# Ordering of the GpSimd zero-fills in the count-matrix block of a four-layer GNN kernel

A Trainium2 kernel in raw Bass, reviewed for correctness before it was run.

## The reference

~~~python
import numpy as np
import jax
import jax.numpy as jnp
def _softmax(x, axis=-1):
    return jax.nn.softmax(x, axis=axis)
def _gelu(x):
    return jax.nn.gelu(x, approximate=True)
def _silu(x):
    return jax.nn.silu(x)
def _sigmoid(x):
    return jax.nn.sigmoid(x)
def _layernorm(x, axis=-1, eps=1e-05):
    m = jnp.mean(x, axis=axis, keepdims=True)
    v = jnp.var(x, axis=axis, keepdims=True)
    return (x - m) / jnp.sqrt(v + eps)
def _scatter_add(tgt, idx, src, axis=0):
    return tgt.at[idx].add(src)
def _segment_sum(src, seg, n):
    return jax.ops.segment_sum(src, seg, n)
kernel_name = 'mk_gnn_resnorm_d4_gnn_r32_c1c59d'
def setup_inputs(seed: int=0):
    np.random.seed(seed)
    _w = jnp.asarray
    def _rec_inputs():
        import jax
        import jax.numpy as jnp
        _gk = jax.random.key(seed)
        x = -0.000202 + 1 * jax.random.normal(jax.random.fold_in(_gk, 1), (3125, 64), jnp.float32)
        _s = jax.random.randint(jax.random.fold_in(_gk, 2), (25000,), 0, 3125, jnp.int32)
        _d = jax.random.randint(jax.random.fold_in(_gk, 3), (25000,), 0, 3125, jnp.int32)
        _loop = jnp.arange(3125, dtype=jnp.int32)
        src = jnp.concatenate([_s, _d, _loop])
        dst = jnp.concatenate([_d, _s, _loop])
        _o = jnp.argsort(dst, stable=True)
        src = src[_o]
        dst = dst[_o]
        edge_weight = jax.random.uniform(jax.random.fold_in(_gk, 13), (53125,), jnp.float32, 0.0, 1)
        edge_weight1 = jax.random.uniform(jax.random.fold_in(_gk, 14), (53125, 1), jnp.float32, 0.0, 0.999999)
        node_vec1 = 0.0014194 + 1.00024 * jax.random.normal(jax.random.fold_in(_gk, 15), (3125, 1), jnp.float32)
        return (x, src, dst, edge_weight, edge_weight1, node_vec1)
    x, src, dst, edge_weight, edge_weight1, node_vec1 = _rec_inputs()
    def _L0_gnn_setup():
        import jax, jax.numpy as jnp
        import numpy as np
        N_NODES = 3125
        N_EDGES = 50000
        IN_CH = 64
        HID_CH = 64
        def _gcn_layer(x, src, dst, W, b, num_nodes):
            h = x @ W
            msgs = h[src]
            agg = jax.ops.segment_sum(msgs, dst, num_segments=num_nodes)
            return agg + b
        key = jax.random.key(seed)
        k1, k2, k3, k4, k5, k6 = jax.random.split(key, 6)
        v0 = jax.random.normal(k1, (N_NODES, IN_CH), dtype=jnp.float32)
        edge_index = jax.random.randint(k2, (2, N_EDGES), 0, N_NODES, dtype=jnp.int64)
        W1 = jax.random.normal(k3, (IN_CH, HID_CH), dtype=jnp.float32) / np.sqrt(IN_CH)
        b1 = jnp.zeros((HID_CH,), dtype=jnp.float32)
        W2 = jax.random.normal(k4, (HID_CH, HID_CH), dtype=jnp.float32) / np.sqrt(HID_CH)
        b2 = jnp.zeros((HID_CH,), dtype=jnp.float32)
        return {'v0': v0, 'edge_index': edge_index, 'W1': W1, 'b1': b1, 'W2': W2, 'b2': b2}
    _L0_gnn_all = _L0_gnn_setup()
    _L0_gnn_in = {k: v for k, v in _L0_gnn_all.items() if k in ('W1', 'b1', 'W2', 'b2')}
    del _L0_gnn_all
    def _L1_gnn_setup():
        import jax, jax.numpy as jnp
        import numpy as np
        N_NODES = 50000
        N_EDGES = 25000
        NODE_NF = 64
        HIDDEN_NF = 128
        def _linear_params(key, fan_in, fan_out):
            kw, kb = jax.random.split(key)
            bound = 1.0 / np.sqrt(fan_in)
            W = jax.random.uniform(kw, (fan_in, fan_out), minval=-bound, maxval=bound, dtype=jnp.float32)
            b = jax.random.uniform(kb, (fan_out,), minval=-bound, maxval=bound, dtype=jnp.float32)
            return (W, b)
        key = jax.random.key(seed)
        ks = jax.random.split(key, 8)
        h = jax.random.normal(ks[0], (N_NODES, NODE_NF), dtype=jnp.float32)
        row = jax.random.randint(ks[1], (N_EDGES,), 0, N_NODES)
        col = jax.random.randint(ks[2], (N_EDGES,), 0, N_NODES)
        dist = jax.random.uniform(ks[3], (N_EDGES, 1), dtype=jnp.float32)
        eW1, eb1 = _linear_params(ks[4], 2 * NODE_NF + 1, HIDDEN_NF)
        eW2, eb2 = _linear_params(ks[5], HIDDEN_NF, HIDDEN_NF)
        nW1, nb1 = _linear_params(ks[6], HIDDEN_NF + NODE_NF, HIDDEN_NF)
        nW2, nb2 = _linear_params(ks[7], HIDDEN_NF, NODE_NF)
        return {'h': h, 'row': row, 'col': col, 'dist': dist, 'eW1': eW1, 'eb1': eb1, 'eW2': eW2, 'eb2': eb2, 'nW1': nW1, 'nb1': nb1, 'nW2': nW2, 'nb2': nb2}
    _L1_gnn_all = _L1_gnn_setup()
    _L1_gnn_in = {k: v for k, v in _L1_gnn_all.items() if k in ('eW1', 'eb1', 'eW2', 'eb2', 'nW1', 'nb1', 'nW2', 'nb2')}
    del _L1_gnn_all
    def _L2_gnn_setup():
        import jax, jax.numpy as jnp
        import numpy as np
        N = 50000
        E = 50000
        IN_DIM = 64
        OUT_DIM = 64
        key = jax.random.key(seed)
        ks = jax.random.split(key, 8)
        mu = jax.random.normal(ks[0], (N, IN_DIM), dtype=jnp.float32)
        x = jax.random.normal(ks[1], (N, 1), dtype=jnp.float32)
        edge_index = jax.random.randint(ks[2], (2, E), 0, N, dtype=jnp.int64)
        edge_w = jax.random.uniform(ks[3], (E,), dtype=jnp.float32)
        W1 = jax.random.normal(ks[4], (OUT_DIM, 1), dtype=jnp.float32) * (1.0 / 1.0)
        W2 = jax.random.normal(ks[5], (OUT_DIM, 1), dtype=jnp.float32) * (1.0 / 1.0)
        W3 = jax.random.normal(ks[6], (OUT_DIM, IN_DIM), dtype=jnp.float32) * (1.0 / np.sqrt(IN_DIM))
        W4 = jax.random.normal(ks[7], (OUT_DIM, 3 * OUT_DIM), dtype=jnp.float32) * (1.0 / np.sqrt(3 * OUT_DIM))
        return {'mu': mu, 'x': x, 'edge_index': edge_index, 'edge_w': edge_w, 'W1': W1, 'W2': W2, 'W3': W3, 'W4': W4}
    _L2_gnn_all = _L2_gnn_setup()
    _L2_gnn_in = {k: v for k, v in _L2_gnn_all.items() if k in ('W1', 'W2', 'W3', 'W4')}
    del _L2_gnn_all
    def _L3_gnn_setup():
        import jax, jax.numpy as jnp
        import numpy as np
        N = 3125
        E = 50000
        DIN = 64
        DOUT = 64
        K = 10
        T = 1.0
        key = jax.random.key(seed)
        k1, k2, k3 = jax.random.split(key, 3)
        x = jax.random.normal(k1, (N, DIN), dtype=jnp.float32)
        W = jax.random.normal(k2, (K + 1, DIN, DOUT), dtype=jnp.float32) / np.sqrt(DIN).astype(np.float32)
        bias = jnp.zeros((DOUT,), dtype=jnp.float32)
        edge_index = jax.random.randint(k3, (2, E), 0, N, dtype=jnp.int32)
        return {'x': x, 'W': W, 'bias': bias, 'edge_index': edge_index, 'num_nodes': N}
    _L3_gnn_all = _L3_gnn_setup()
    _L3_gnn_in = {k: v for k, v in _L3_gnn_all.items() if k in ('W', 'bias')}
    del _L3_gnn_all
    return {'x': x, 'src': src, 'dst': dst, 'edge_weight': edge_weight, 'edge_weight1': edge_weight1, 'node_vec1': node_vec1, 'L0_gnn_W1': _L0_gnn_in['W1'], 'L0_gnn_b1': _L0_gnn_in['b1'], 'L0_gnn_W2': _L0_gnn_in['W2'], 'L0_gnn_b2': _L0_gnn_in['b2'], 'L1_gnn_eW1': _L1_gnn_in['eW1'], 'L1_gnn_eb1': _L1_gnn_in['eb1'], 'L1_gnn_eW2': _L1_gnn_in['eW2'], 'L1_gnn_eb2': _L1_gnn_in['eb2'], 'L1_gnn_nW1': _L1_gnn_in['nW1'], 'L1_gnn_nb1': _L1_gnn_in['nb1'], 'L1_gnn_nW2': _L1_gnn_in['nW2'], 'L1_gnn_nb2': _L1_gnn_in['nb2'], 'L2_gnn_W1': _L2_gnn_in['W1'], 'L2_gnn_W2': _L2_gnn_in['W2'], 'L2_gnn_W3': _L2_gnn_in['W3'], 'L2_gnn_W4': _L2_gnn_in['W4'], 'L3_gnn_W': _L3_gnn_in['W'], 'L3_gnn_bias': _L3_gnn_in['bias']}
def reference(x, src, dst, edge_weight, edge_weight1, node_vec1, L0_gnn_W1, L0_gnn_b1, L0_gnn_W2, L0_gnn_b2, L1_gnn_eW1, L1_gnn_eb1, L1_gnn_eW2, L1_gnn_eb2, L1_gnn_nW1, L1_gnn_nb1, L1_gnn_nW2, L1_gnn_nb2, L2_gnn_W1, L2_gnn_W2, L2_gnn_W3, L2_gnn_W4, L3_gnn_W, L3_gnn_bias):
    import jax
    import jax.numpy as jnp
    def _L0_gnn_ref(v0, edge_index, W1, b1, W2, b2):
        import jax, jax.numpy as jnp
        import numpy as np
        N_NODES = 3125
        N_EDGES = 50000
        IN_CH = 64
        HID_CH = 64
        def _gcn_layer(x, src, dst, W, b, num_nodes):
            h = x @ W
            msgs = h[src]
            agg = jax.ops.segment_sum(msgs, dst, num_segments=num_nodes)
            return agg + b
        src, dst = (edge_index[0], edge_index[1])
        n = v0.shape[0]
        x = jax.nn.relu(_gcn_layer(v0, src, dst, W1, b1, n))
        return _gcn_layer(x, src, dst, W2, b2, n)
    def _L1_gnn_ref(h, row, col, dist, eW1, eb1, eW2, eb2, nW1, nb1, nW2, nb2):
        import jax, jax.numpy as jnp
        import numpy as np
        N_NODES = 50000
        N_EDGES = 25000
        NODE_NF = 64
        HIDDEN_NF = 128
        def _linear_params(key, fan_in, fan_out):
            kw, kb = jax.random.split(key)
            bound = 1.0 / np.sqrt(fan_in)
            W = jax.random.uniform(kw, (fan_in, fan_out), minval=-bound, maxval=bound, dtype=jnp.float32)
            b = jax.random.uniform(kb, (fan_out,), minval=-bound, maxval=bound, dtype=jnp.float32)
            return (W, b)
        edge_in = jnp.concatenate([h[row], h[col], dist], axis=1)
        e = jax.nn.silu(edge_in @ eW1 + eb1)
        e = jax.nn.silu(e @ eW2 + eb2)
        agg = jax.ops.segment_sum(e, row, num_segments=h.shape[0])
        node_in = jnp.concatenate([h, agg], axis=1)
        out = jax.nn.silu(node_in @ nW1 + nb1) @ nW2 + nb2
        return out
    def _L2_gnn_ref(mu, x, edge_index, edge_w, W1, W2, W3, W4):
        import jax, jax.numpy as jnp
        import numpy as np
        N = 50000
        E = 50000
        IN_DIM = 64
        OUT_DIM = 64
        relu = jax.nn.relu
        n_nodes = mu.shape[0]
        h_x = relu(x @ W1.T)
        h_e = relu(edge_w[:, None] @ W2.T)
        h_mu = relu(mu @ W3.T)
        dst = edge_index[1]
        src = edge_index[0]
        cat_feat = jnp.concatenate([h_x[dst], h_e, h_mu[dst]], axis=1)
        agg = jax.ops.segment_sum(cat_feat, src, num_segments=n_nodes)
        agg = relu(agg @ W4.T)
        return relu(h_x + h_mu + agg)
    def _L3_gnn_ref(x, W, bias, edge_index, num_nodes):
        import jax, jax.numpy as jnp
        import numpy as np
        N = 3125
        E = 50000
        DIN = 64
        DOUT = 64
        K = 10
        T = 1.0
        row, col = (edge_index[0], edge_index[1])
        ones = jnp.ones((edge_index.shape[1],), dtype=x.dtype)
        deg = jax.ops.segment_sum(ones, row, num_segments=num_nodes)
        dinv = jnp.where(deg > 0, 1.0 / jnp.sqrt(jnp.where(deg > 0, deg, 1.0)), 0.0)
        norm = dinv[row] * dinv[col]
        def L_apply(h):
            msg = norm[:, None] * h[col]
            return h - jax.ops.segment_sum(msg, row, num_segments=num_nodes)
        out = jnp.zeros((num_nodes, W.shape[2]), dtype=x.dtype)
        h_k = x
        inv_f = 1.0
        for k in range(K + 1):
            out = out + h_k @ W[k] * inv_f
            if k < K:
                h_k = -T * L_apply(h_k)
                inv_f = inv_f / (k + 1)
        return out + bias
    edge_index = jnp.stack([src, dst])
    x = _layernorm(x + _L0_gnn_ref(x, edge_index, L0_gnn_W1, L0_gnn_b1, L0_gnn_W2, L0_gnn_b2), axis=-1)
    x = _layernorm(x + _L1_gnn_ref(x, src, dst, edge_weight1, L1_gnn_eW1, L1_gnn_eb1, L1_gnn_eW2, L1_gnn_eb2, L1_gnn_nW1, L1_gnn_nb1, L1_gnn_nW2, L1_gnn_nb2), axis=-1)
    x = _layernorm(x + _L2_gnn_ref(x, node_vec1, edge_index, edge_weight, L2_gnn_W1, L2_gnn_W2, L2_gnn_W3, L2_gnn_W4), axis=-1)
    x = _layernorm(x + _L3_gnn_ref(x, L3_gnn_W, L3_gnn_bias, edge_index, 3125), axis=-1)
    return x
_drawn_inputs = setup_inputs
def setup_inputs(seed=0):
    import zlib
    import numpy as np
    out = dict(_drawn_inputs(seed))
    spreads = {'L0_gnn_b1': (0.0, 0.384), 'L0_gnn_b2': (0.0, 2.0), 'L3_gnn_bias': (0.0, 0.1)}
    factors = {'edge_weight1': 64.0, 'L1_gnn_eb1': 3.528, 'L1_gnn_nb1': 5.923}
    for name, (base, spread) in spreads.items():
        noise = np.random.default_rng([zlib.crc32(name.encode()), seed]).standard_normal(out[name].shape)
        drawn = base * np.exp(spread * noise) if base else spread * noise
        out[name] = jnp.asarray(drawn.astype(out[name].dtype))
    for name, factor in factors.items():
        out[name] = (out[name] * factor).astype(out[name].dtype)
    return out
~~~

## The kernel before

This version failed with a data race:

~~~text
RaceCondition: Serialization hazard (Pool instruction with Q7 core 4 writing SBUF partitions 64-79 then Pool instruction with Q7 core 0 writing SBUF partitions 64-79): the earlier instruction is Pool instruction #34 and engine Pool is only synchronized with Pool instructions through #31 when the current instruction issues; two Q7 cores both reading, or both writing, the same 16 SBUF partitions at the same time can corrupt data and hang the Pool engine (seen on trn2 hardware). Make the Pool engine wait for the earlier instruction's completion before it issues the current one.
Earlier instruction:
I-1174 :  PL Memset out=[dt.bfloat16@panel1_set+3125:[[3128, 125], [1, 3]]] mode=Const constant=0 
Current instruction:
I-1175 :  PL Memset out=[dt.float32@L0_W1_set+4096:[[64, 61], [1, 64]]] mode=Const constant=0 
~~~

Parts that the change does not touch are left out, as marked.

~~~python
import math
import numpy as np
import concourse.bass as bass
from concourse import mybir
from contextlib import ExitStack, contextmanager
F32, BF16, I32 = mybir.dt.float32, mybir.dt.bfloat16, mybir.dt.int32
ALU = mybir.AluOpType
ACT = mybir.ActivationFunctionType
X = mybir.AxisListType.X
P = 128
V, E, D, H = 3125, 53125, 64, 128
NB = 25
B = V // NB
CH = E // B
W = 18
WIN = P * W
CAP = P
NC = NB + 1
NT = NB * NC
MW = 3128
KMAX = 10
REC = 8
DUP = 4
WP = 7
GROUPS = [list(range(g, min(g + 4, NC))) for g in range(0, NC, 4)]
EPS = 1e-5
HEAD = 16
SPAN = 112
# ... lines 29 to 49 left out
def place_edges(nc, a, c, t):
    with ExitStack() as s:
        sb = lambda n, sh, d: s.enter_context(nc.sbuf_tensor(n, sh, d))
        sem = lambda n: s.enter_context(nc.semaphore(n))
# ... lines 54 to 64 left out
        ps_cnt = s.enter_context(nc.psum_tensor("ps_cnt", [P, 512], F32))
        ps_rank = [s.enter_context(nc.psum_tensor(f"ps_rank{i}", [P, 512], F32)) for i in range(2)]
        ps_slot = [s.enter_context(nc.psum_tensor(f"ps_slot{i}", [P, 512], F32)) for i in range(2)]
        dst_in, counted, start_sum, start_ready = map(sem, ("dst_in", "counted", "start_sum", "start_ready"))
        edges_in, pool_edges_in, weights_in, consts = map(sem, ("edges_in", "pool_edges_in", "weights_in", "consts"))
        HALF = (NB + 1) // 2
# ... lines 71 to 76 left out
        with nc.Block() as block:
# ... lines 78 to 87 left out
            @block.gpsimd
            def _(pool):
                nc.gpsimd.memset(c.ones[:], 1.0)
                nc.gpsimd.memset(c.ones_bf[:], 1.0)
# ... lines 92 to 102 left out
                nc.gpsimd.iota(iotac[:], [[1, NC], [0, DUP]], base=1, channel_multiplier=0,
                               allow_small_or_imprecise_dtypes=True).then_inc(consts, 1)
                pool.wait_ge(consts, 1)
                nc.gpsimd.affine_select(out=c.ident[:], in_=c.ones[:], compare_op=ALU.is_equal, fill=0.0, base=0,
                                        pattern=[[-1, P]], channel_multiplier=1)
                nc.gpsimd.affine_select(out=c.ident_bf[:], in_=c.ones_bf[:], compare_op=ALU.is_equal, fill=0.0,
                                        base=0, pattern=[[-1, P]], channel_multiplier=1)
                nc.gpsimd.affine_select(out=upto[:], in_=c.ones_bf[:], compare_op=ALU.is_ge, fill=0.0, base=0,
                                        pattern=[[1, P]], channel_multiplier=-1).then_inc(consts, 1)
                pool.wait_ge(start_ready, 1)
                load_windows(pool, ew, a["edges"], 18, NB, pool_edges_in)
                pool.wait_ge(pool_edges_in, 16 * (NB - 18))
            @block.vector
            def _(dve):
# ... lines 117 to 155 left out
        SET = 5
        with nc.Block() as block:
# ... lines 158 to 248 left out
            @block.gpsimd
            def _(pool):
                pool.wait_ge(cast, 2)
                for i in range(2):
                    nc.gpsimd.tensor_tensor(w_rest[i][:], ww[:, :, :, i], rec[:, :, :, 2 + 3 * i], ALU.subtract
                                            ).then_inc(cut, 1)
                pool.wait_ge(cast, 4)
                for i in range(2):
                    nc.gpsimd.tensor_tensor(rec[:, :, :, 4 + 3 * i], w_rest[i][:], rec[:, :, :, 3 + 3 * i],
# ... lines 258 to 276 left out
        HOT = W // 2
        ohr = sb("ohr", [P, 2, W, P], BF16)
        away = sb("away", [P, W - HOT, P], BF16)
        ohc = sb("ohc", [P, 2, W, NC, DUP], BF16)
        rows = sb("rows", [P, 2, REC // DUP, W, NC * DUP], BF16)
        stage = sb("stage", [P, 2, W - HOT], F32)
        (stage_set, ohc_ready, dve_ready, away_ready, act_ready, win_used, slot_used) = map(sem, (
            "stage_set", "ohc_ready", "dve_part_ready", "away_ready", "act_part_ready", "win_used", "slot_used"))
        window = lambda ap, b: ap[:, bass.ds(b, 1)].rearrange("p o j t -> p (o j) t")
        with nc.Block() as block:
            @block.vector
            def _(dve):
                def body(b, k):
# ... lines 290 to 301 left out
                    for q in range(REC // DUP):
                        last = nc.vector.tensor_tensor(
                            rows[:, k, q].rearrange("p j (c t) -> p j c t", t=DUP), ohc[:, k],
                            window(rec, b)[:, :, q * DUP:(q + 1) * DUP].unsqueeze(2).broadcast_to([P, W, NC, DUP]),
                            ALU.mult)
# ... lines 307 to 309 left out
            def _(pe):
                pe.sem_inc(win_used, 2)
                def body(b, k):
# ... lines 313 to 315 left out
                    for j in range(W):
                        last = nc.tensor.matmul(ps_slot[k][:, 0:NC * REC], ohr[:, k, j, :], rows[:, k, :, j, :],
                                                start=(j == 0), stop=(j == W - 1))
                    last.then_inc(win_used, 1)
# ... lines 320 to 338 left out
                        keep_slots(b - 1, 1 - k)
                in_pairs(act, NB, body)
                keep_slots(NB - 1, 0)
def edge_tables(nc, c, t, slots, rows_d):
    with ExitStack() as s:
        sb = lambda n, sh, d: s.enter_context(nc.sbuf_tensor(n, sh, d))
        sem = lambda n: s.enter_context(nc.semaphore(n))
        minus = sb("minus", [P, NT], F32)
        row_sb = sb("row_sb", [B, NC, P], BF16)
        ps = [s.enter_context(nc.psum_tensor(f"ps_row{i}", [P, 8, P], BF16)) for i in range(4)]
        over = sb("over", [P, 5 * NB], BF16)
        tab = sb("tab", [P, 5, NC, NB], BF16)
        done, overs, tabbed, pool_tabbed, rowed, row_out, rows_out = map(sem, (
            "table_step", "overs", "tabbed", "pool_tabbed", "rowed", "row_out", "rows_out"))
        by_col = lambda ap: ap.rearrange("p (c b) -> p c b", b=NB)
        wv = lambda k: by_col(t.wparts[:, k, :])
        parts_of = slots[:].rearrange("p b (q c r) -> p q r c b", q=REC // DUP, r=DUP)
        field = [parts_of[:, r // DUP, r % DUP] for r in range(REC)]
        w = field[5:8]
        with nc.Block() as block:
            @block.vector
            def _(dve):
                v = nc.vector
                v.tensor_copy(over[:, 0:DUP * NB].rearrange("p (r b) -> p r b", b=NB), parts_of[:, 0, :, NB, :])
                v.tensor_copy(over[:, DUP * NB:], parts_of[:, 1, 0, NB, :]).then_inc(overs, 1)
                v.tensor_copy(by_col(t.src1[:]), field[0])
                v.tensor_copy(by_col(t.dst1[:]), field[1])
                v.tensor_scalar(by_col(minus[:]), w[0], 0.0, -1.0, ALU.is_lt, ALU.mult).then_inc(done, 1)
                for r in range(3):
                    v.scalar_tensor_tensor(wv(r), w[0], 0.0, w[r], ALU.is_gt, ALU.mult)
                dve.wait_ge(done, 1)
                for r in range(3):
                    v.tensor_tensor(wv(3 + r), by_col(minus[:]), w[r], ALU.mult)
            @block.gpsimd
            def _(pool):
                for f in (3, 4):
                    nc.gpsimd.tensor_copy(tab[:, f], field[f]).then_inc(pool_tabbed, 1)
                nc.gpsimd.memset(t.wparts[:, 6, :], 1.0)
            @block.tensor
            def _(pe):
                for i in range(NC):
                    if i < NB:
                        f, j = divmod(i, 5)
                        pe.wait_ge(*((tabbed, f + 1) if f < 3 else (pool_tabbed, f - 2)))
                        some = tab[:, f, 5 * j:5 * j + 5, :].rearrange("p c b -> p (c b)")
                    else:
                        pe.wait_ge(overs, 1)
                        some = over[:]
                    last = nc.tensor.transpose(ps[i // 8][0:B, i % 8, :], some, c.ident_bf[:])
                    if i % 8 == 7 or i == NC - 1:
                        last.then_inc(rowed, 1)
            @block.scalar
            def _(act):
                for f in range(3):
                    nc.scalar.copy(tab[:, f], field[f]).then_inc(tabbed, 1)
                for g in range(4):
                    n = min(8, NC - 8 * g)
                    act.wait_ge(rowed, g + 1)
                    nc.scalar.copy(row_sb[:, 8 * g:8 * g + n, :], ps[g][0:B, 0:n, :]).then_inc(row_out, 1)
            @block.sync
            def _(sp):
                blocks = rows_d.rearrange("(q c r) -> q c r", c=NC, r=P)
                main = rows_d.rearrange("(n u c r) -> u c n r", u=5, c=NC, r=P)
                sp.wait_ge(row_out, 4)
                for u in range(5):
                    sp.dma_start(main[u, 0:NB], row_sb[u * NB:(u + 1) * NB, 0:NB, :]).then_inc(rows_out, 16)
                sp.dma_start(blocks[:, NB, :], row_sb[:, NB, :]).then_inc(rows_out, 16)
                sp.wait_ge(rows_out, 16 * 6)
def l0_inputs(nc, ctx, t):
    sb = lambda n, sh, d: ctx.enter_context(nc.sbuf_tensor(f"L0_{n}", sh, d))
    sem = lambda n: ctx.enter_context(nc.semaphore(f"L0_{n}"))
    l = Bag()
    l.W1, l.W2, l.b1, l.b2 = sb("W1", [B, D], F32), sb("W2", [P, D], F32), sb("b1", [D, 1], F32), sb("b2", [B, D], F32)
    l.groups = [range(g, min(g + 6, NB)) for g in range(0, NB, 6)]
    xa = t.xa[:].rearrange("p b d -> p (b d)")
    l.xT = [xa[:, i * 6 * B:(i + 1) * 6 * B] for i in range(2)]
    l.small_in, l.x_in, l.xT_in = sem("small_in"), sem("x_in"), [sem("xT0_in"), sem("xT1_in")]
    return l
def load_xT(sp, a, l, g):
    lo, hi = l.groups[g][0] * B, (l.groups[g][-1] + 1) * B
    sp.dma_start(l.xT[g % 2][0:D, 0:hi - lo], a["xT"][:, lo:hi]).then_inc(l.xT_in[g % 2], 16)
def l1_weights(nc, ctx):
    sb = lambda n, sh, d: ctx.enter_context(nc.sbuf_tensor(f"L1_{n}", sh, d))
    w = Bag()
    w.eWa, w.eWb, w.eW2 = sb("eWa", [P, H], F32), sb("eWb", [P, H], F32), sb("eW2", [H, H], F32)
    w.nWa, w.nWb, w.nW2 = sb("nWa", [P, H], F32), sb("nWb", [H, H], F32), sb("nW2", [H, D], F32)
    w.eb1, w.nb1, w.nb2 = sb("eb1", [H, 1], F32), sb("nb1", [H, 1], F32), sb("nb2", [B, D], F32)
    w.wd, w.eb2 = sb("wd", [P, H], F32), sb("eb2", [P, H], F32)
    w.w_in = ctx.enter_context(nc.semaphore("L1_weights_in"))
    return w
def load_l1_weights(sp, a, w):
    n = "L1_gnn_"
    for out_, in_ in ((w.eWa[0:D], a[n + "eW1"][0:D]), (w.eWb[0:D], a[n + "eW1"][D:2 * D]), (w.eW2[:], a[n + "eW2"]),
                      (w.nWa[0:D], a[n + "nW1"][0:D]), (w.nWb[:], a[n + "nW1"][D:D + H]), (w.nW2[:], a[n + "nW2"]),
                      (w.eb1[:], a[n + "eb1"].rearrange("(d o) -> d o", o=1)),
                      (w.nb1[:], a[n + "nb1"].rearrange("(d o) -> d o", o=1)),
                      (w.nb2[:], a[n + "nb2"].partition_broadcast(B)),
                      (w.wd[:], a[n + "eW1"][2 * D].partition_broadcast(P)),
                      (w.eb2[:], a[n + "eb2"].partition_broadcast(P))):
        sp.dma_start(out_, in_).then_inc(w.w_in, 16)
def count_matrices(nc, a, c, t, m2_d, l0):
    with ExitStack() as s:
        sb = lambda n, sh, d: s.enter_context(nc.sbuf_tensor(n, sh, d))
        sem = lambda n: s.enter_context(nc.semaphore(n))
        pb = lambda n: s.enter_context(nc.psum_tensor(n, [P, 512], F32))
        NG, NU, EV = len(GROUPS), 3, 7
        unit_of = lambda u: range(8 * u, 8 * u + 8)
        onehot = [sb(f"onehot{i}", [P, 20, P], BF16) for i in range(2)]
        hot_of = lambda k, u: onehot[(NU * k + u) % 2]
        stage = [sb(f"codes{i}", [P, NC, 2, DUP], BF16) for i in range(2)]
        panel = [sb(f"panel{i}", [B, MW], BF16) for i in range(2)]
        ring = [s.enter_context(nc.psum_tensor(f"ps_count{i}", [P, 2, 512], F32)) for i in range(3)]
        WS, XS = pb("ps_w"), pb("ps_extra")
        in_ring = lambda n: ring[n % 3][0:B, :, 0:4 * B].rearrange("p h (c n) -> p h c n", n=B)
        stored = [sem("panel0_stored"), sem("panel1_stored")]
        padded, staged, hot_ready, counted, moved, added, wdone = map(sem, (
            "padded", "codes_staged", "onehots_ready", "counted", "blocks_moved", "extras_added", "w_summed"))
        src1 = t.src1[:].rearrange("p (c b) -> p c b", b=NB)
        dst1 = t.dst1[:].rearrange("p (c b) -> p c b", b=NB)
        wparts = t.wparts[:].rearrange("p k (c b) -> p k c b", b=NB)
        with nc.Block() as block:
            @block.gpsimd
            def _(pool):
                nc.gpsimd.memset(t.mat[0:B, :, V:MW], 0.0)
                for k in range(2):
                    nc.gpsimd.memset(panel[k][:, V:MW], 0.0)
                for rows in (l0.W1[D:B], l0.W2[D:P], l0.xT[0][D:B], l0.xT[1][D:B]):
                    last = nc.gpsimd.memset(rows, 0.0)
                last.then_inc(padded, 1)
            @block.vector
            def _(dve):
                def add_extras(b, k):
                    dve.wait_ge(moved, EV * b + EV)
                    v = panel[k][:, bass.ds(b * B, B)]
                    nc.vector.tensor_tensor(v, v, XS[0:B, 2 * B:3 * B], ALU.add)
                    m = t.mat[0:B, bass.ds(b, 1), bass.ds(b * B, B)].rearrange("p o n -> p (o n)")
                    nc.vector.tensor_tensor(m, m, XS[0:B, 3 * B:4 * B], ALU.add).then_inc(added, 1)
                def stage_codes(b, k):
                    if not (isinstance(b, int) and b == 0):
                        dve.wait_ge(hot_ready, NG * (b - 1))
                    for e, codes in enumerate((src1, dst1)):
                        last = nc.vector.tensor_copy(
                            stage[k][:, :, e, :],
                            codes[:, :, bass.ds(b, 1)].rearrange("p c o -> p (c o)").unsqueeze(2).broadcast_to(
                                [P, NC, DUP]))
                    last.then_inc(staged, 1)
                def one_hots(k, g):
                    n, u = 2 * len(GROUPS[g]), min(g // 2, NU - 1)
                    lo = 8 * g - 16 * u
                    by4 = [P, n, P // DUP, DUP]
                    codes = stage[k][:].rearrange("p c e t -> p (c e) t")[:, 8 * g:8 * g + n, :]
                    nc.vector.tensor_tensor(
                        hot_of(k, u)[:, lo:lo + n, :].rearrange("p e (m t) -> p e m t", t=DUP),
                        c.iota1_bf[:].rearrange("p (m t) -> p m t", t=DUP).unsqueeze(1).broadcast_to(by4),
                        codes.unsqueeze(2).broadcast_to(by4), ALU.is_equal).then_inc(hot_ready, 1)
                def body(b, k):
                    dve.wait_ge(staged, b + 1)
                    for g in range(NG):
                        if g == 4:
                            dve.wait_ge(counted, EV * b + 2)
                        elif g in (0, 2) and not (isinstance(b, int) and b == 0):
                            dve.wait_ge(counted, EV * b - 3 if g == 0 else EV * b)
                        one_hots(k, g)
                        if g == 2 and not (isinstance(b, int) and b == NB - 1):
                            stage_codes(b + 1, 1 - k)
                        if g == 3 and not (isinstance(b, int) and b == 0):
                            add_extras(b - 1, 1 - k)
                stage_codes(0, 0)
                in_pairs(dve, NB, body, last=2)
                add_extras(NB - 1, 0)
                dve.wait_ge(counted, EV * NB)
                nc.vector.tensor_copy(t.wsum[:].rearrange("p b w -> p (b w)"), WS[0:B, 0:NB * WP]).then_inc(wdone, 1)
            @block.tensor
            def _(pe):
                def body(b, k):
                    start = isinstance(b, int) and b == 0
                    part = lambda n, i: ring[n % 3][:, i // 4, i % 4 * B:i % 4 * B + B]
                    def sum_weights(s1, cc, to, first=False, last=False):
                        nc.tensor.matmul(WS[:, to], s1, wparts[:, :, cc, bass.ds(b, 1)].rearrange("p w o -> p (w o)"),
                                         start=first, stop=last)
                    def room(n):
                        if n >= 3:
                            pe.wait_ge(moved, EV * b + n - 2)
                        elif not start:
                            pe.wait_ge(moved, EV * b + n - 3)
                    for u in range(NU):
                        hot = hot_of(k, u)
                        s1, d1 = (lambda i: hot[:, 2 * i, :]), (lambda i: hot[:, 2 * i + 1, :])
                        for i, cc in enumerate(unit_of(u)):
                            if i % 4 == 0:
                                pe.wait_ge(hot_ready, NG * b + cc // 4 + 1)
                            if i == 0:
                                room(2 * u)
                            last = nc.tensor.matmul(part(2 * u, i), d1(i), s1(i)[:, 0:B], start=True, stop=True)
                        last.then_inc(counted, 1)
                        room(2 * u + 1)
                        for i, cc in enumerate(unit_of(u)):
                            last = nc.tensor.matmul(part(2 * u + 1, i), s1(i), d1(i)[:, 0:B], start=True, stop=True)
                            sum_weights(s1(i), cc, slice(cc * WP, (cc + 1) * WP), start and cc == 0)
                            if i == 7:
                                last.then_inc(counted, 1)
                    pe.wait_ge(hot_ready, NG * b + NG)
                    if not start:
                        pe.wait_ge(added, b)
                    for i, cc in ((8, NB - 1), (9, NB)):
                        o = (i - 8) * 2 * B
                        nc.tensor.matmul(XS[:, o:o + B], d1(i), s1(i)[:, 0:B], start=True, stop=True)
                        sum_weights(s1(i), cc, slice(cc * WP, (cc + 1) * WP) if cc < NB else bass.ds(b * WP, WP),
                                    last=(cc == NB and isinstance(b, int) and b == NB - 1))
                        last = nc.tensor.matmul(XS[:, o + B:o + 2 * B], s1(i), d1(i)[:, 0:B], start=True, stop=True)
                    last.then_inc(counted, 1)
                in_pairs(pe, NB, body, last=2)
            @block.scalar
            def _(act):
                act.wait_ge(padded, 1)
                def body(b, k):
                    start = isinstance(b, int) and b == 0
                    for u in range(NU):
                        tiles = unit_of(u)
                        act.wait_ge(counted, EV * b + 2 * u + 1)
                        if u == 0 and not start:
                            act.wait_ge(stored[k], 16 * (b - k) + 32)
                        nc.scalar.copy(panel[k][:, tiles[0] * B:(tiles[-1] + 1) * B].rearrange(
                            "p (h c n) -> p h c n", h=2, n=B), in_ring(2 * u)).then_inc(moved, 1)
                        act.wait_ge(counted, EV * b + 2 * u + 2)
                        nc.scalar.copy(t.mat[0:B, tiles[0]:tiles[-1] + 1, bass.ds(b * B, B)].rearrange(
                            "p (h c) n -> p h c n", h=2), in_ring(2 * u + 1)).then_inc(moved, 1)
                    act.wait_ge(counted, EV * b + EV)
                    nc.scalar.copy(panel[k][:, (NB - 1) * B:V], XS[0:B, 0:B])
                    nc.scalar.copy(t.mat[0:B, NB - 1, bass.ds(b * B, B)], XS[0:B, B:2 * B]).then_inc(moved, 1)
                in_pairs(act, NB, body)
            @block.sync
            def _(sp):
                sp.dma_start(l0.W1[0:D], a["L0_gnn_W1"]).then_inc(l0.small_in, 16)
                sp.dma_start(l0.W2[0:D], a["L0_gnn_W2"]).then_inc(l0.small_in, 16)
                sp.dma_start(l0.b1[:], a["L0_gnn_b1"].rearrange("(d o) -> d o", o=1)).then_inc(l0.small_in, 16)
                sp.dma_start(l0.b2[:], a["L0_gnn_b2"].partition_broadcast(B)).then_inc(l0.small_in, 16)
                sp.dma_start(t.xb[:], a["x"].rearrange("(b p) d -> p b d", p=B)).then_inc(l0.x_in, 16)
                for g in range(2):
                    load_xT(sp, a, l0, g)
                for k in range(2):
                    sp.sem_inc(stored[k], 32)
                def body(b, k):
                    sp.wait_ge(added, b + 1)
                    for to, of in spans(m2_d[bass.ds(b, 1)].rearrange("o p n -> p (o n)"), panel[k][:]):
                        sp.dma_start(to, of).then_inc(stored[k], 16)
                in_pairs(sp, NB, body)
                sp.wait_ge(stored[0], 32 * ((NB + 1) // 2) + 32)
                sp.wait_ge(stored[1], 32 * (NB // 2) + 32)
def spread(pe, nc, mat, ob, parts, ps):
    for kb in range(NB):
        last = nc.tensor.matmul(ps[:, 0:3 * D], mat[0:B, kb, ob * B:ob * B + P],
                                parts[:, kb].rearrange("p r d -> p (r d)"), start=(kb == 0), stop=(kb == NB - 1))
    return last
# ... lines 593 to 629 left out
def gcn_layers(nc, a, c, t, l0, l1):
    with ExitStack() as s:
        sb = lambda n, sh, d: s.enter_context(nc.sbuf_tensor(f"L0_{n}", sh, d))
        sem = lambda n: s.enter_context(nc.semaphore(f"L0_{n}"))
        pb = lambda n: s.enter_context(nc.psum_tensor(f"L0_{n}", [P, 512], F32))
# ... lines 635 to 646 left out
        with nc.Block() as block:
# ... lines 648 to 653 left out
            @block.gpsimd
            def _(pool):
                nc.gpsimd.memset(hT[0][D:P], 0.0).then_inc(zeroed, 1)
                nc.gpsimd.memset(hT[1][D:P], 0.0).then_inc(zeroed, 1)
# ... lines 658 to 710 left out
            def _(dve):
                S = Steps(dve, step)
# ... lines 713 to 757 left out
def edge_network(nc, a, c, t, rows_d, m2_d, w, l2):
    HOT = NC * P
    with ExitStack() as s:
        sb = lambda n, sh, d: s.enter_context(nc.sbuf_tensor(f"L1_{n}", sh, d))
        sem = lambda n: s.enter_context(nc.semaphore(f"L1_{n}"))
        pb = lambda n: s.enter_context(nc.psum_tensor(f"L1_{n}", [P, 512], F32))
# ... lines 764 to 784 left out
        o += 16 * H
        assert o <= (NB - HEAD) * MW
        e2_of = lambda k, g: e2[(0, 1, 2, 0, 1, 2, 0, 1, 2, 3, 0, 1, 2, 3)[k * len(GROUPS) + g]]
        aggs = [sb(f"aggs{i}", [H, B], F32) for i in range(2)]
# ... lines 789 to 794 left out
        rows_in, src_in = [sem("rows0_in"), sem("rows1_in")], [sem("src0_in"), sem("src1_in")]
        rows = rows_d.rearrange("(f b n) -> f b n", f=5, b=NB)
        of_block = lambda f, b: rows[f, bass.ds(b, 1)].rearrange("o n -> (o n)")
        def load_rows(sp, b, k):
            sp.dma_start(srow[k][:], of_block(0, b).partition_broadcast(P)).then_inc(src_in[k], 16)
            sp.dma_start(drow[k][0:SPAN, :], of_block(1, b).partition_broadcast(SPAN)).then_inc(rows_in[k], 16)
            sp.dma_start(drow[k][SPAN:B, :], of_block(1, b).partition_broadcast(B - SPAN)).then_inc(rows_in[k], 16)
            sp.dma_start(drow[k][B:P, :], rows[2:5, bass.ds(b, 1)].rearrange("f o n -> f (o n)")
                         ).then_inc(rows_in[k], 16)
        NG = len(GROUPS)
# ... lines 805 to 809 left out
        with nc.Block() as block:
# ... lines 811 to 818 left out
            @block.gpsimd
            def _(pool):
                nc.gpsimd.memset(l2.mix[D:P], 0.0).then_inc(mix_clear, 1)
                nc.gpsimd.memset(l2.W3T[D:P], 0.0)
                nc.gpsimd.memset(x1T[D:P], 0.0).then_inc(zeroed, 1)
                pool.wait_ge(zeroed, 1)
                nc.gpsimd.memset(x1T[0:D, NB * B:], 0.0)
            @block.tensor
# ... lines 827 to 860 left out
            def _(dve):
                S = Steps(dve, prep)
# ... lines 863 to 889 left out
        with nc.Block() as block:
            @block.sync
            def _(sp):
                def panel(i):
                    for to, of in spans(t.mat[:, bass.ds(i, 1), :].rearrange("p o n -> p (o n)"),
                                        m2_d[bass.ds(i, 1)].rearrange("o p n -> p (o n)")):
# ... lines 896 to 899 left out
                def with_panel(b, k):
                    body(b, k)
                    panel(b)
                sp.wait_ge(xs_ready, 1)
                panel(0)
                with_panel(1, 1)
                pairs(sp, 2, HEAD, lambda b, k: with_panel(b, 1 - k))
# ... lines 907 to 1033 left out
            def _(dve):
                S = Steps(dve, step)
# ... lines 1036 to 1120 left out
def l2_weights(nc, ctx):
    sb = lambda n, sh, d: ctx.enter_context(nc.sbuf_tensor(f"L2_{n}", sh, d))
# ... lines 1123 to 1126 left out
    w.w_in = ctx.enter_context(nc.semaphore("L2_weights_in"))
# ... lines 1128 to 1134 left out
def message_layer(nc, a, c, t, m2_d, l2):
    with ExitStack() as s:
        sb = lambda n, sh, d: s.enter_context(nc.sbuf_tensor(f"L2_{n}", sh, d))
        sem = lambda n: s.enter_context(nc.semaphore(f"L2_{n}"))
        pb = lambda n: s.enter_context(nc.psum_tensor(f"L2_{n}", [P, 512], F32))
# ... lines 1140 to 1161 left out
        with nc.Block() as block:
# ... lines 1163 to 1166 left out
            @block.gpsimd
            def _(pool):
                for i in range(2):
                    nc.gpsimd.memset(x2T[i][D:P], 0.0).then_inc(zeroed, 1)
                nc.gpsimd.memset(feat[D:P], 0.0).then_inc(feat_clear, 1)
                pool.wait_ge(nv_in, 16)
                for g in range(len(groups)):
                    nv = feat[D:D + 2, cols(g)]
# ... lines 1175 to 1245 left out
            def _(dve):
                S = Steps(dve, step)
# ... lines 1248 to 1291 left out
def polynomial_layer(nc, a, c, t, out):
    with ExitStack() as s:
        sb = lambda n, sh, d: s.enter_context(nc.sbuf_tensor(f"L3_{n}", sh, d))
        sem = lambda n: s.enter_context(nc.semaphore(f"L3_{n}"))
        pb = lambda n: s.enter_context(nc.psum_tensor(f"L3_{n}", [P, 512], F32))
# ... lines 1297 to 1320 left out
        PER = 4
        with nc.Block() as block:
            @block.sync
            def _(sp):
                sp.dma_start(Wk[0:D], a["L3_gnn_W"].rearrange("k i o -> i k o")).then_inc(w_in, 16)
                sp.dma_start(bias[:], a["L3_gnn_bias"].partition_broadcast(B)).then_inc(w_in, 16)
                rows = out.rearrange("(b p) d -> p b d", p=B)
                for i, blocks in enumerate(halves(2)):
                    sp.wait_ge(written, i + 1)
                    sp.dma_start(rows[:, blocks], t.xb[:, blocks]).then_inc(stored, 16)
                sp.wait_ge(stored, 32)
            @block.gpsimd
            def _(pool):
                nc.gpsimd.memset(Wk[D:P], 0.0).then_inc(zeroed, 1)
                nc.gpsimd.memset(x3T[D:P], 0.0).then_inc(zeroed, 1)
# ... lines 1336 to 1416 left out
            def _(dve):
                S = Steps(dve, step)
# ... lines 1419 to 1492 left out
def cleared_semaphores(nc, prefix, *names):
    sems = [nc.alloc_semaphore(name=f"{prefix}_{n}") for n in names]
# ... lines 1495 to 1497 left out
def edge_sums(nc, name, g, table, pick, node, acc):
    C = D + 3
    with ExitStack() as s:
        sb = lambda n, sh, d: s.enter_context(nc.sbuf_tensor(f"{name}_{n}", sh, d))
        pick_i, node_f, rows = sb("pick_i", [B, 1], I32), sb("node_f", [B, 1], F32), sb("rows", [B, C], F32)
        ps = s.enter_context(nc.psum_tensor(f"{name}_ps", [P, 4, 512], F32))
        turn = sb("turn", [B, 1], F32)
# ... lines 1505 to 1507 left out
        with nc.Block() as block:
            @block.vector
            def _(dve):
# ... lines 1511 to 1514 left out
                with dve.Fori(0, CH) as it:
# ... lines 1516 to 1518 left out
                    nc.vector.tensor_copy(node_f[:], node[:, bass.ds(it, 1)])
                    nc.vector.tensor_copy(rows[:, D:C], g.own[:, bass.ds(it, 1), :].rearrange("p o k -> p (o k)")
                                          ).then_inc(staged, 1)
                    dve.wait_ge(staged, it + 1)
# ... lines 1523 to 1530 left out
            @block.gpsimd
            def _(pool):
                with pool.Fori(0, CH) as it:
                    pool.wait_ge(staged, it + 1)
                    nc.gpsimd.tensor_tensor(turn[:], g.ident[0:B, 0:1], g.ident[0:B, 0:1], ALU.add
                                            ).then_inc(turns, 1)
                    nc.gpsimd.indirect_dma_start(
                        out=rows[:, 0:D], out_offset=None, in_=table,
                        in_offset=bass.IndirectOffsetOnAxis(ap=pick_i[:, 0:1], axis=0)).then_inc(gathered, 16)
            @block.tensor
            def _(pe):
                with pe.Fori(0, CH) as it:
                    pe.wait_ge(gathered, 16 * it + 16)
                    pe.wait_ge(hot_ready, it + 1)
                    for k, blocks in enumerate(banks):
                        for i, b in enumerate(blocks):
                            last = nc.tensor.matmul(ps[0:B, k, i * C:(i + 1) * C], g.hot[:, b * B:(b + 1) * B],
                                                    rows[:], start=True, stop=True)
                    last.then_inc(product, 1)
def edge_network_sums(nc, g, p_table, q_table, wd, eb1, eb2, eW2, acc):
    with ExitStack() as s:
        sb = lambda n, sh, d: s.enter_context(nc.sbuf_tensor(f"EN_{n}", sh, d))
# ... lines 1553 to 1556 left out
        ps = s.enter_context(nc.psum_tensor("EN_ps", [P, 4, 512], F32))
        ps_t = s.enter_context(nc.psum_tensor("EN_ps_t", [P, 512], F32))
        ps_z = s.enter_context(nc.psum_tensor("EN_ps_z", [P, 512], F32))
# ... lines 1560 to 1565 left out
        with nc.Block() as block:
# ... lines 1567 to 1597 left out
            @block.gpsimd
            def _(pool):
                with pool.Fori(0, CH) as it:
                    pool.wait_ge(staged, it + 1)
                    nc.gpsimd.tensor_tensor(turn[:], g.ident[0:B, 0:1], g.ident[0:B, 0:1], ALU.add
                                            ).then_inc(turns, 1)
# ... lines 1604 to 1635 left out
def node_product(nc, name, g, terms, out, bias):
    with ExitStack() as s:
        N = out.shape[2]
        staged_rows = [s.enter_context(nc.sbuf_tensor(f"{name}_rows{i}", [B, w.shape[0]], F32))
                       for i, (_, w) in enumerate(terms)]
        rowsT = [s.enter_context(nc.sbuf_tensor(f"{name}_rowsT{i}", [w.shape[0], B], F32))
                 for i, (_, w) in enumerate(terms)]
        ps_t = [s.enter_context(nc.psum_tensor(f"{name}_ps_t{i}", [P, 512], F32)) for i in range(len(terms))]
        ps = s.enter_context(nc.psum_tensor(f"{name}_ps", [P, 512], F32))
        staged, turned, rows_t, product, kept = s.enter_context(cleared_semaphores(
            nc, name, "staged", "turned", "rowsT_ready", "product", "kept"))
        with nc.Block() as block:
            @block.vector
            def _(dve):
                dve.sem_inc(kept, 1)
                with dve.Fori(0, NB) as b:
                    dve.wait_ge(kept, b + 1)
                    for (rows, w), st in zip(terms, staged_rows):
                        last = nc.vector.tensor_copy(
                            st[:], rows[:, bass.ds(b, 1), 0:w.shape[0]].rearrange("p o d -> p (o d)"))
                    last.then_inc(staged, 1)
                    dve.wait_ge(product, b + 1)
# ... lines 1658 to 1673 left out
            def _(act):
                with act.Fori(0, NB) as b:
# ... lines 1676 to 1678 left out
                    last.then_inc(rows_t, 1)
def store_rows(nc, name, table, rows):
    with cleared_semaphores(nc, name, "stored") as (stored,), nc.Block() as block:
        @block.sync
        def _(sp):
            sp.dma_start(table.rearrange("(b p) d -> p b d", p=B), rows).then_inc(stored, 16)
            sp.wait_ge(stored, 16)
def add_and_normalize(nc, name, c, g, x, y):
    with ExitStack() as s:
        step, var, root = s.enter_context(cleared_semaphores(nc, name, "norm_step", "var_ready", "std_ready"))
        with nc.Block() as block:
            @block.vector
            def _(dve):
                S = Steps(dve, step)
# ... lines 1693 to 1697 left out
def any_order(nc, a, c, x, y, out):
    with ExitStack() as s:
        sb = lambda n, sh, d: s.enter_context(nc.sbuf_tensor(f"any_{n}", sh, d))
# ... lines 1701 to 1713 left out
        table = nc.dram_tensor("any_table", [V, D], F32).ap()
        p_table, q_table = nc.dram_tensor("any_p", [V, H], F32).ap(), nc.dram_tensor("any_q", [V, H], F32).ap()
# ... lines 1716 to 1733 left out
        LOADS = len(tables) + 4
        with nc.Block() as block:
# ... lines 1736 to 1744 left out
            @block.gpsimd
            def _(pool):
                nc.gpsimd.iota(g.nodes[:], [[1, V]], base=0, channel_multiplier=0,
                               allow_small_or_imprecise_dtypes=True)
# ... lines 1749 to 1866 left out
def program(nc, a, out):
    with ExitStack() as ctx:
        sb = lambda n, sh, d: ctx.enter_context(nc.sbuf_tensor(n, sh, d))
# ... lines 1870 to 1878 left out
        rows_d = nc.dram_tensor("rows_d", [5 * NT * P], BF16).ap()
        m2_d = nc.dram_tensor("m2_d", [NB, B, MW], BF16).ap()
        t.xa, t.xb = sb("xa", [B, NB, D], F32), sb("xb", [B, NB, D], F32)
        with ExitStack() as right:
            t.dst1 = right.enter_context(nc.sbuf_tensor("dst1", [P, NT], F32, side="right"))
            t.wparts = right.enter_context(nc.sbuf_tensor("wparts", [P, WP, NT], BF16, side="right"))
            with nc.sbuf_tensor("slots", [P, NB, NC * REC], BF16) as slots:
# ... lines 1886 to 1889 left out
            with nc.If(placed == E):
                with ExitStack() as fast:
                    t.mat = fast.enter_context(nc.sbuf_tensor("mat", [P, NB, MW], BF16))
# ... lines 1893 to 1905 left out
_WEIGHTS = ["L0_gnn_W1", "L0_gnn_b1", "L0_gnn_W2", "L0_gnn_b2", "L1_gnn_eW1", "L1_gnn_eb1", "L1_gnn_eW2", "L1_gnn_eb2",
            "L1_gnn_nW1", "L1_gnn_nb1", "L1_gnn_nW2", "L1_gnn_nb2", "L2_gnn_W1", "L2_gnn_W2", "L3_gnn_W",
            "L3_gnn_bias"]
def kernel(**inputs):
# ... lines 1910 to 1922 left out
    a = {n: nc.dram_tensor(f"in_{n}", v.shape, mybir.dt.from_np(v.dtype), kind="ExternalInput").ap()
         for n, v in put.items()}
    out = nc.dram_tensor("out", [V, D], F32, kind="ExternalOutput").ap()
# ... lines 1926 to 1929 left out
~~~

## The change

The count-matrix block zeroes the pad columns of `t.mat` and both panels on GpSimd, then the unused contraction rows of the layer-0 weights and of the two `xT` buffers. The first three fills start at partition 0 and the other four at partition 64, so different Q7 cores serve the same partitions. The change signals `padded` after the second panel fill and makes GpSimd wait for it before the partition-64 fills. ScalarE's existing wait on `padded` now covers only the pad columns.

~~~diff
--- before.py
+++ after.py
@@ -460,12 +460,13 @@
             @block.gpsimd
             def _(pool):
                 nc.gpsimd.memset(t.mat[0:B, :, V:MW], 0.0)
                 for k in range(2):
-                    nc.gpsimd.memset(panel[k][:, V:MW], 0.0)
+                    last = nc.gpsimd.memset(panel[k][:, V:MW], 0.0)
+                last.then_inc(padded, 1)
+                pool.wait_ge(padded, 1)
                 for rows in (l0.W1[D:B], l0.W2[D:P], l0.xT[0][D:B], l0.xT[1][D:B]):
-                    last = nc.gpsimd.memset(rows, 0.0)
-                last.then_inc(padded, 1)
+                    nc.gpsimd.memset(rows, 0.0)
             @block.vector
             def _(dve):
                 def add_extras(b, k):
                     dve.wait_ge(moved, EV * b + EV)
~~~

## The check

The check is the build for the chip, then a run in the instruction-level simulator with its race detector on. The run must end, and the outputs must be finite and agree with the reference within bounds. The ways it can end:

A. it passes
B. a data race: two accesses to the same memory (SBUF, PSUM or DRAM) that nothing orders, a PSUM bank conflict among them
C. a semaphore race: a wait that different increments can meet, or an increment or clear that is not ordered with a wait and can change what the wait sees
D. deadlock or hang: instructions wait on each other for ever, whether the build finds the cycle, the simulator stops, or the run times out
E. NaN or inf turns up in an output or on the way
F. wrong values: finite, but they differ from the reference by more than the check allows
G. a read of memory that was never written or still holds another tile's data, or an access out of bounds
H. the build refuses the kernel: no space, an operand or instruction that the hardware rules do not allow, or a check of the builder such as low-precision accumulation
I. the chip stops the program with an error

## The review, before the run

**The reported hazard.** The tool message maps a fill starting at partition 0 to core 4 on partitions 64-79, and one starting at partition 64 to core 0 on the same partitions. The Trainium skill's GPSIMD reference says consecutive Pool instructions are no barrier between cores and that a completion semaphore is needed. The block now issues #32 (`t.mat`), #33 and #34 (panels), all from partition 0. `last.then_inc(padded, 1)` sits on #34, and `pool.wait_ge(padded, 1)` precedes #35. Each core runs its shares in order, so completion of #34 on all cores also covers #32 and #33.

**The four later fills.** `l0.W1[D:B]`, `l0.W2[D:P]`, `l0.xT[0][D:B]` and `l0.xT[1][D:B]` all start at 64. They span 61 or 64 partitions, so cores 0-3 keep the same partitions throughout. No new cross-core pair arises.

**Count of `padded`.** There is one increment in total and two waits for 1, on Pool and ScalarE. The increment precedes Pool's own wait in its stream, so Pool cannot block itself. No second increment exists to confuse a wait.

**What ScalarE loses.** It may now run beside the partition-64 fills. It writes only `panel` and `t.mat` columns below V, and those fills touch W1, W2 and the `xa` view. SP stores a whole panel, pads included. That order still holds: panel fill, `padded`, ScalarE, `moved`, VectorE, `added`, SP.

**Who orders the row fills now.** They carry no increment, and PE needs them in `gcn_layers`, a later Block. The old message says Pool was synchronized through #31 when #35 issued. By the count above, #31 is `memset(t.wparts[:, 6, :], 1.0)`, which ends the previous block with no increment. The Block boundary therefore supplies completion.

**DMA beside the fills.** SP loads `W1[0:D]`, `W2[0:D]` and `xT[..][0:D]`, partitions 0-63. The fills are on 64 and up. The two `xT` slices take 1500 of 1600 columns and do not overlap.

**Later Pool code.** `hT`, `mix`, `W3T`, `x1T[D:P]`, `x2T`, `feat`, `Wk` and `x3T` all start at 64. The one fill from 0, `x1T[0:D, NB * B:]`, covers partitions 0-63 and follows a wait. The feature operations in `message_layer` start at 64 as well. Some Pool lines are not visible.

**Rest of the block.**
- `counted` and `moved` both advance 7 per trip.
- Ring reuse asks for `EV * b + n - 2` or `EV * b + n - 3`, which is exactly the copy three ring uses earlier.
- `stored[k]` starts at 32 and gains 32 per store. At b=2, ScalarE asks for 64, which matches.
- PSUM is three two-bank rings plus `WS` and `XS`, eight banks in all. `WS` sets start only once, so later columns overwrite first and then accumulate.
- `XS` reuse is held by `pe.wait_ge(added, b)`.

**Least trusted place.** In the second half of each unit, `last` is the count matmul, and `sum_weights(s1(i), ...)` follows it. `last.then_inc(counted, 1)` therefore does not cover the final weight-sum matmul, which reads `s1(7)`, entry 14 of the one-hot buffer. VectorE waits for `EV * b + 2` at g=4, then rewrites entries 8-15 of that buffer at g=5 with no further wait. The same shape occurs at g=1 after `EV * b - 3`.

If the detector counts that stationary operand as a fresh read, the pair is unordered by one PE instruction. The adjacent matmul uses the same `s1(7)`, so the weights may not be read again, but no visible line settles this.

The change does not touch that loop. Its careful same-engine waits, such as `dve.wait_ge(hot_ready, NG * (b - 1))`, suggest it has been through the detector. The already guarded Pool sequence in `edge_network` suggests later stages have too. The old run stopped before this loop could be exercised, so the doubt is only reduced.

Numerics and pad values are unchanged: the same bytes are zeroed before the same consumers.

Chances: A 69, B 18, C 2, D 2, E 1, F 4, G 2, H 1, I 1.

Forecast: A.

## The result

The version failed with a data race.

~~~text
RaceCondition: Single-core race (core 0)
WRITE(onehot0) without proper synchronization with prior op READ(onehot0) which is PE instruction #752, but this WRITE is only synchronized with PE instructions through #751.
Prior Instruction I-1364 :  PE Matmult out=[dt.float32@ps_w_set+49:[[512, 128], [1, 7]]] in=[dt.bfloat16@wparts_set+175:[[4550, 128], [650, 7]], dt.bfloat16@onehot0_set+1792:[[2560, 128], [1, 128]]] start_tensor_calc=False stop_tensor_calc=False tile_size=(128, 128) tile_position=(0, 0) 
Current Instruction I-1194 : DVE TensorTensor out=[dt.bfloat16@onehot0_set+1024:[[2560, 128], [1, 1024]]] in=[dt.bfloat16@iota1_bf_set:[[128, 128], [0, 8], [1, 128]], dt.bfloat16@codes0_set+160:[[208, 128], [4, 8], [0, 32], [1, 4]]] op=AluOpType.is_equal  update:S[onehots_ready]++1
~~~

## The repair

A later version passed the same check. Against the failing version:

~~~diff
--- before.py
+++ after.py
@@ -528,22 +528,21 @@
                         for i, cc in enumerate(unit_of(u)):
                             if i % 4 == 0:
                                 pe.wait_ge(hot_ready, NG * b + cc // 4 + 1)
                             if i == 0:
                                 room(2 * u)
                             last = nc.tensor.matmul(part(2 * u, i), d1(i), s1(i)[:, 0:B], start=True, stop=True)
                         last.then_inc(counted, 1)
                         room(2 * u + 1)
                         for i, cc in enumerate(unit_of(u)):
+                            sum_weights(s1(i), cc, slice(cc * WP, (cc + 1) * WP), start and cc == 0)
                             last = nc.tensor.matmul(part(2 * u + 1, i), s1(i), d1(i)[:, 0:B], start=True, stop=True)
-                            sum_weights(s1(i), cc, slice(cc * WP, (cc + 1) * WP), start and cc == 0)
-                            if i == 7:
-                                last.then_inc(counted, 1)
+                        last.then_inc(counted, 1)
                     pe.wait_ge(hot_ready, NG * b + NG)
                     if not start:
                         pe.wait_ge(added, b)
                     for i, cc in ((8, NB - 1), (9, NB)):
                         o = (i - 8) * 2 * B
                         nc.tensor.matmul(XS[:, o:o + B], d1(i), s1(i)[:, 0:B], start=True, stop=True)
                         sum_weights(s1(i), cc, slice(cc * WP, (cc + 1) * WP) if cc < NB else bass.ds(b * WP, WP),
                                     last=(cc == NB and isinstance(b, int) and b == NB - 1))
                         last = nc.tensor.matmul(XS[:, o + B:o + 2 * B], s1(i), d1(i)[:, 0:B], start=True, stop=True)
~~~

## Why

**The cause.** These lines stand in the second half of each unit on PE:

`last = nc.tensor.matmul(part(2 * u + 1, i), s1(i), d1(i)[:, 0:B], start=True, stop=True)`
`sum_weights(s1(i), cc, slice(cc * WP, (cc + 1) * WP), start and cc == 0)`
`if i == 7:` / `last.then_inc(counted, 1)`

The `then_inc` is written below `sum_weights`, but it attaches to `last`. `sum_weights` returns nothing, so `last` is still the count matmul. The final weight-sum matmul of each unit is issued after the signalled instruction, and it also reads the one-hot buffer.

**The prior instruction.** PE #752 writes `ps_w_set+49`, and 49 = 7 * `WP`, so cc = 7. It reads `wparts_set+175`, and 175 = 7 * 25 + 0, so b = 0. Its other operand is `onehot0_set+1792`, and 1792 = 14 * 128, which is entry 14, or `s1(7)`. It is the weight sum at i = 7 of unit 0 in trip b = 0. The code places the signalled count matmul directly before it, which fits #751.

**The current instruction.** The VectorE operation reads `codes0_set+160`. One code entry is 4 wide and a group starts at entry 8 * g, so 160 = 8 * 5 * 4 and g = 5. Then u = 2 and lo = 40 - 32 = 8. The destination starts at 8 * 128 = 1024 and covers entries 8 to 15 of `onehot[(3 * 0 + 2) % 2]`, which is `onehot0`. Entry 14 is inside that range.

**The order.** Before g = 4 in trip 0, VectorE does `dve.wait_ge(counted, EV * b + 2)`, that is 2. Unit 0's second increment satisfies it. Group 4 rewrites entries 0 to 7, which cannot touch entry 14. Group 5 has no wait of its own, so VectorE knows PE only through #751.

The same gap exists at g = 1 of later trips. The wait `EV * b - 3` ends at unit 1's second increment, and g = 1 rewrites entries 8 to 15. Unit 2 is covered, because the extras' increment comes after its last weight sum.

**The repair.** It moves `sum_weights` above the count matmul, so the count matmul at i = 7 is the last reader of the buffer in each unit's own loop. The increment on it now covers both reads. This is a real cure: the released value comes after the last use, for every unit and trip.

Replacing `if i == 7:` by an increment after the loop signals the same instruction and cures nothing by itself. The first write to `WS` is still the cc = 0 weight sum, so its start flag keeps its place.

**The reviewed change.** It did not create this fault; the loop is the same before and after. The earlier run ended on the Pool hazard. The repaired version keeps the Pool wait and passed, so that change stands.

**Not settled.** No run shows whether the g = 1 place alone would have been reported, though the repair covers it.

## On a chip

Nothing orders the two accesses, and the Trainium skill's page "Trainium Architecture — The Big Picture" calls unsynchronised access to one memory a real hazard; an overlap could sum tile 7's weights with tile 23's one-hot codes. The overlap looks unlikely, since no wait separates #752 from #751, while VectorE must first finish group 4's 1,024 elements per partition, about 533 ns at the two per cycle that the skill's "VectorE: DVE Perf Modes" allows at best. No chip run is shown.

## The review in hindsight

The review named the cause and chose another letter. Its "Least trusted place" gives the unsignalled weight sum, `s1(7)` as entry 14, the wait for `EV * b + 2`, the unguarded rewrite at g=5 and the second place at g=1. All of that agrees with the message, except that the message does not mention the g=1 place, which rests on the code alone.

It then gave B only 18 on two grounds. The first was "If the detector counts that stationary operand as a fresh read". The code speaks against that doubt: `nc.tensor.matmul(WS[:, to], s1, ...)` is a separate instruction that names the buffer as an operand. Sharing `s1(7)` with its neighbour does not remove that operand.

The second was that the loop's waits "suggest it has been through the detector". The review itself undercuts it two sentences later: "The old run stopped before this loop could be exercised". With no run past that point shown, tidy waits on other pairs were weak evidence for this one. "The change does not touch that loop" was also beside the point, since the check runs the whole kernel.

The review had already found "no further wait" between g = 4 and g = 5, and `body` bears it out; `add_extras` is skipped at b = 0. The remaining step was to count the weight sum's operand as a read, which would have closed the case for B.

## What to carry to other kernels

Where one engine signals that its compute instructions are done with a buffer, check that the increment is on the last of them that reads the buffer, on a later compute instruction of that engine, or behind a drain or wait of that engine that covers that read; a `then_inc` written lower in the source still belongs to the instruction it is called on. A helper call between `last = ...` and `last.then_inc(...)` deserves a look at what it issues and reads. When a fix clears the first reported hazard, the code that the earlier run never reached has not been checked by that run, so an unordered pair found there by counting should be forecast as a failure.
